# A change to a kernel

A Trainium2 kernel in Tile for eight cores. Each change is traced through the code before it is run; then its result is given, and at the end why.

## The reference

~~~python
import numpy as np
import jax
import jax.numpy as jnp
def _softmax(x, axis=-1):
    return jax.nn.softmax(x, axis=axis)
def _gelu(x):
    return jax.nn.gelu(x, approximate=True)
def _silu(x):
    return jax.nn.silu(x)
def _sigmoid(x):
    return jax.nn.sigmoid(x)
def _layernorm(x, axis=-1, eps=1e-05):
    m = jnp.mean(x, axis=axis, keepdims=True)
    v = jnp.var(x, axis=axis, keepdims=True)
    return (x - m) / jnp.sqrt(v + eps)
def _scatter_add(tgt, idx, src, axis=0):
    return tgt.at[idx].add(src)
def _segment_sum(src, seg, n):
    return jax.ops.segment_sum(src, seg, n)
kernel_name = 'mk_cond_resid_d2_seqx_r4_352840'
def setup_float32(seed: int=0):
    np.random.seed(seed)
    _w = jnp.asarray
    def _rec_inputs():
        import jax
        import jax.numpy as jnp
        _rk = jax.random.key(0)
        x = 8.748e-05 + 1 * jax.random.normal(jax.random.fold_in(_rk, 1), (4, 512, 512), jnp.float32)
        _lenS = 512 - jax.random.randint(jax.random.fold_in(_rk, 7), (4,), 0, max(1, 512 // 4) + 1, jnp.int32)
        _lenS2 = 512 - jax.random.randint(jax.random.fold_in(_rk, 8), (4,), 0, max(1, 512 // 4) + 1, jnp.int32)
        fside_BxSx1_0 = -0.00499425 + 1.0058 * jax.random.normal(jax.random.fold_in(_rk, 11), (4, 512, 1), jnp.float32)
        cond_2048 = 0.00513981 + 1.0024 * jax.random.normal(jax.random.fold_in(_rk, 12), (4, 512), jnp.float32)
        return (x, fside_BxSx1_0, cond_2048)
    x, fside_BxSx1_0, cond_2048 = _rec_inputs()
    def _L0_cond_setup():
        import jax, jax.numpy as jnp
        import numpy as np
        G, N, K = (16, 512, 5120)
        key = jax.random.key(0)
        k1, k2, k3 = jax.random.split(key, 3)
        return {'emb_s': jax.random.normal(k1, (G, N, 1), dtype=jnp.float32), 'emb_t': jax.random.normal(k2, (G, 1, N), dtype=jnp.float32), 'attention_weights': jax.random.normal(k3, (G, N, N), dtype=jnp.float32), 'k': K}
    _L0_cond_all = _L0_cond_setup()
    _L0_cond_in = {k: v for k, v in _L0_cond_all.items() if k in ()}
    del _L0_cond_all
    def _L1_cond_setup():
        import jax, jax.numpy as jnp
        import numpy as np
        DIM = 512
        H = 16
        DH = 128
        INNER = H * DH
        MLP = 4 * DIM
        B, T = (2, 512)
        EPS = 1e-06
        def _ln(x):
            mu = jnp.mean(x, axis=-1, keepdims=True)
            var = jnp.var(x, axis=-1, keepdims=True)
            return (x - mu) * jax.lax.rsqrt(var + EPS)
        key = jax.random.key(0)
        ks = jax.random.split(key, 12)
        s = 0.02
        return {'x': jax.random.normal(ks[0], (B, T, DIM), jnp.float32), 'timestep_embed': jax.random.normal(ks[1], (B, DIM), jnp.float32), 'ada_w': jax.random.normal(ks[2], (DIM, 6 * DIM), jnp.float32) * s, 'ada_b': jnp.zeros((6 * DIM,), jnp.float32), 'qkv_w': jax.random.normal(ks[3], (DIM, 3 * INNER), jnp.float32) * s, 'qkv_b': jnp.zeros((3 * INNER,), jnp.float32), 'out_w': jax.random.normal(ks[4], (INNER, DIM), jnp.float32) * s, 'out_b': jnp.zeros((DIM,), jnp.float32), 'ffn_w1': jax.random.normal(ks[5], (DIM, MLP), jnp.float32) * s, 'ffn_b1': jnp.zeros((MLP,), jnp.float32), 'ffn_w2': jax.random.normal(ks[6], (MLP, DIM), jnp.float32) * s, 'ffn_b2': jnp.zeros((DIM,), jnp.float32)}
    _L1_cond_all = _L1_cond_setup()
    _L1_cond_in = {k: v for k, v in _L1_cond_all.items() if k in ('ada_w', 'ada_b', 'qkv_w', 'qkv_b', 'out_w', 'out_b', 'ffn_w1', 'ffn_b1', 'ffn_w2', 'ffn_b2')}
    del _L1_cond_all
    return {'x': x, 'fside_BxSx1_0': fside_BxSx1_0, 'cond_2048': cond_2048, 'L1_cond_ada_w': _L1_cond_in['ada_w'], 'L1_cond_ada_b': _L1_cond_in['ada_b'], 'L1_cond_qkv_w': _L1_cond_in['qkv_w'], 'L1_cond_qkv_b': _L1_cond_in['qkv_b'], 'L1_cond_out_w': _L1_cond_in['out_w'], 'L1_cond_out_b': _L1_cond_in['out_b'], 'L1_cond_ffn_w1': _L1_cond_in['ffn_w1'], 'L1_cond_ffn_b1': _L1_cond_in['ffn_b1'], 'L1_cond_ffn_w2': _L1_cond_in['ffn_w2'], 'L1_cond_ffn_b2': _L1_cond_in['ffn_b2']}
def reference_float32(x, fside_BxSx1_0, cond_2048, L1_cond_ada_w, L1_cond_ada_b, L1_cond_qkv_w, L1_cond_qkv_b, L1_cond_out_w, L1_cond_out_b, L1_cond_ffn_w1, L1_cond_ffn_b1, L1_cond_ffn_w2, L1_cond_ffn_b2):
    import jax
    import jax.numpy as jnp
    def _L0_cond_ref(emb_s, emb_t, attention_weights, k):
        import jax, jax.numpy as jnp
        import numpy as np
        G, N, K = (16, 512, 5120)
        g, n = (emb_s.shape[0], emb_s.shape[1])
        adj = emb_s * emb_t
        att = jax.nn.softmax(attention_weights, axis=-1) * (1.0 / np.sqrt(n).astype(np.float32))
        adj = adj * att
        diag = jnp.arange(n)
        adj = adj.at[:, diag, diag].set(-jnp.inf)
        flat = adj.reshape(g, n * n)
        _, idx = jax.lax.top_k(flat, k)
        rows = jnp.arange(g)[:, None]
        out = jnp.zeros((g, n * n), dtype=adj.dtype).at[rows, idx].set(1.0)
        return out.reshape(g, n, n)
    def _L1_cond_ref(x, timestep_embed, ada_w, ada_b, qkv_w, qkv_b, out_w, out_b, ffn_w1, ffn_b1, ffn_w2, ffn_b2):
        import jax, jax.numpy as jnp
        import numpy as np
        DIM = 512
        H = 16
        DH = 128
        INNER = H * DH
        MLP = 4 * DIM
        B, T = (2, 512)
        EPS = 1e-06
        def _ln(x):
            mu = jnp.mean(x, axis=-1, keepdims=True)
            var = jnp.var(x, axis=-1, keepdims=True)
            return (x - mu) * jax.lax.rsqrt(var + EPS)
        Bc, Tc, D = x.shape
        ada = (timestep_embed @ ada_w + ada_b)[:, None, :]
        shift1, scale1, gate1, shift2, scale2, gate2 = jnp.split(ada, 6, axis=-1)
        x1 = _ln(x) * (1.0 + scale1) + shift1
        qkv = (x1 @ qkv_w + qkv_b).reshape(Bc, Tc, 3, H, DH)
        q, k, v = (qkv[:, :, 0], qkv[:, :, 1], qkv[:, :, 2])
        scale = DH ** (-0.5)
        attn = jnp.einsum('bthd,bshd->bhts', q, k) * scale
        attn = jax.nn.softmax(attn, axis=-1)
        attn_out = jnp.einsum('bhts,bshd->bthd', attn, v).reshape(Bc, Tc, INNER)
        attn_out = attn_out @ out_w + out_b
        x = x + gate1 * attn_out
        x2 = _ln(x) * (1.0 + scale2) + shift2
        h = jax.nn.gelu(x2 @ ffn_w1 + ffn_b1, approximate=False)
        x = x + gate2 * (h @ ffn_w2 + ffn_b2)
        return x
    x = x + _L0_cond_ref(fside_BxSx1_0, cond_2048[:, None, :], x, 5120)
    x = x + _L1_cond_ref(x, cond_2048, L1_cond_ada_w, L1_cond_ada_b, L1_cond_qkv_w, L1_cond_qkv_b, L1_cond_out_w, L1_cond_out_b, L1_cond_ffn_w1, L1_cond_ffn_b1, L1_cond_ffn_w2, L1_cond_ffn_b2)
    return x
_drawn_inputs = setup_float32
def setup_float32(seed=0):
    import zlib
    import numpy as np
    out = dict(_drawn_inputs(seed))
    spreads = {'L1_cond_ada_b': (0.0, 0.363),
     'L1_cond_qkv_b': (0.0, 0.385),
     'L1_cond_out_b': (0.0, 0.359),
     'L1_cond_ffn_b1': (0.0, 0.672),
     'L1_cond_ffn_b2': (0.0, 0.361)}
    factors = {}
    for name, (base, spread) in spreads.items():
        noise = np.random.default_rng([zlib.crc32(name.encode()), seed]).standard_normal(out[name].shape)
        drawn = base * np.exp(spread * noise) if base else spread * noise
        out[name] = jnp.asarray(drawn.astype(out[name].dtype))
    for name, factor in factors.items():
        out[name] = (out[name] * factor).astype(out[name].dtype)
    return out
def setup_inputs():
    return {k: jnp.asarray(v).astype(jnp.bfloat16) for k, v in setup_float32(0).items()}
def reference(**inputs):
    out = reference_float32(**{k: v.astype(jnp.float32) for k, v in inputs.items()})
    return jax.tree.map(lambda v: v.astype(jnp.bfloat16), out)
~~~

## The kernel

This version passes the check below.

~~~python
from concourse import mybir
import concourse.bass as bass
from concourse.libnrt import PhysicalAddress, logical_to_physical_core_id, get_dma_mask_from_physical
dt = mybir.dt
F32, BF, I32 = dt.float32, dt.bfloat16, dt.int32
A = mybir.AluOpType
ACT = mybir.ActivationFunctionType
X = mybir.AxisListType.X
POOL, SP, DVE, ACTE, PE = (getattr(mybir.EngineType, n) for n in ("Pool", "SP", "DVE", "Activation", "PE"))
H = 8
SCALE = 128.0 ** -0.5
BIG = -3.0e38
K_TOP = 5120.0
NK = 64
NT = 16
KUP = 45.0
HALF = 30.0
WARM1, WARM2 = 5, 9
GEL = 0.64
EST = 4.744 / 512.0 ** 3
def input_shard_spec():
    b = ("core_a", "core_b")
    return {
        "x": (b, None, None),
        "fside_BxSx1_0": (b, None, None),
        "cond_2048": (b, None),
        "L1_cond_out_w": ("hbm", None),
    }
def _peer(arm, r):
    lg = arm.logical - arm.logical % 8 + r
    ph = logical_to_physical_core_id(lg, arm.node_id_4, trn_type="TRN2")
    pa = PhysicalAddress.from_phys(ph)
    return dict(pid=pa.pnc, routing_id=pa.rid, dma_engine_mask=get_dma_mask_from_physical(arm.pa.phys, ph))
def kernel(tc, ins, outs):
    nc = tc.nc
    out = outs[0]
    ins = {k: t[tuple(slice(None) for _ in t.shape)] for k, t in ins.items()}
    from contextlib import ExitStack
    with ExitStack() as es:
        pool = es.enter_context(tc.sbuf_pool(name="sb", bufs=1))
        wk = es.enter_context(tc.sbuf_pool(name="wk", bufs=3))
        psS = es.enter_context(tc.psum_pool(name="psS", bufs=3))
        psT = es.enter_context(tc.psum_pool(name="psT", bufs=1))
        psO = es.enter_context(tc.psum_pool(name="psO", bufs=2))
        psQ = es.enter_context(tc.psum_pool(name="psQ", bufs=2))
        recv = pool.tile([128, 2, 512], BF, name="recv")
        al = pool.tile([128, 2, 8, 512], BF, name="al")
        xb = pool.tile([128, 4, 512], BF, name="xb")
        vec8 = pool.tile([16, 128], BF, name="vec8")
        vec = pool.tile([64, 128], BF, name="vec")
        rows = pool.tile([128, 4, 512], BF, name="rows")
        tb = pool.tile([128, 512], BF, name="tb")
        wada = pool.tile([128, 4, 3072], BF, name="wada")
        wqkv = pool.tile([128, 4, 3, 1024], BF, name="wqkv")
        wo = pool.tile([128, 8, 512], BF, name="wo")
        w1 = pool.tile([128, 4, 2048], BF, name="w1")
        w2 = pool.tile([128, 16, 512], BF, name="w2")
        x_in = ins["x"][0]
        fs = ins["fside_BxSx1_0"].flatten().rearrange("(j p) -> j p", p=128)
        qw = ins["L1_cond_qkv_w"].rearrange("(k p) (t n) -> p k t n", p=128, t=3)
        qb = ins["L1_cond_qkv_b"].rearrange("(t h p) -> t h p", t=3, p=128)
        ab = ins["L1_cond_ada_b"].rearrange("(r p) -> r p", p=128)
        wa = ins["L1_cond_ada_w"].rearrange("(k p) n -> p k n", p=128)
        for arm in tc.SwitchCoreId([SP], n=128):
            hf = arm.logical % 2
            o0, o1 = hf * 256, (1 - hf) * 256
            nc.sync.dma_start(out=xb[:, 0:2, :], in_=x_in[o0:o0 + 256].rearrange("(j p) m -> p j m", p=128))
            nc.sync.dma_start(out=xb[:, 2:4, :], in_=x_in[o1:o1 + 256].rearrange("(j p) m -> p j m", p=128))
            nc.sync.dma_start(out=vec8[0:2, :], in_=fs[hf * 2:hf * 2 + 2])
            nc.sync.dma_start(out=vec8[2:4, :], in_=fs[2 - hf * 2:4 - hf * 2])
            nc.sync.dma_start(out=vec8[4:8, :], in_=ins["cond_2048"].flatten().rearrange("(j p) -> j p", p=128))
            nc.sync.dma_start(out=vec8[8:16, :], in_=ab[0:8])
            nc.sync.dma_start(out=tb[:], in_=ins["cond_2048"][0].partition_broadcast(128))
            nc.sync.dma_start(out=wada[:, :, 0:1024], in_=wa[:, :, 0:1024])
            for t in (2, 0, 1):
                nc.sync.dma_start(out=wqkv[:, :, t, :], in_=qw[:, :, t, hf * 1024:hf * 1024 + 1024])
            for t in (0, 2):
                nc.sync.dma_start(out=vec[t * 8:t * 8 + 8, :], in_=qb[t, hf * 8:hf * 8 + 8])
            nc.sync.dma_start(out=vec[8:16, :], in_=ab[12:20])
            nc.sync.dma_start(out=vec[24:40, :], in_=ins["L1_cond_ffn_b1"].rearrange("(r p) -> r p", p=128))
            nc.sync.dma_start(out=wada[:, :, 1024:3072], in_=wa[:, :, 1024:3072])
            nc.sync.dma_start(out=rows[:, 0, :], in_=ab[8:12].flatten().partition_broadcast(128))
            nc.sync.dma_start(out=rows[:, 1, :], in_=ab[20:24].flatten().partition_broadcast(128))
            nc.sync.dma_start(out=rows[:, 2, :], in_=ins["L1_cond_out_b"].partition_broadcast(128))
            nc.sync.dma_start(out=rows[:, 3, :], in_=ins["L1_cond_ffn_b2"].partition_broadcast(128))
            nc.sync.dma_start(out=w2[:], in_=ins["L1_cond_ffn_w2"].rearrange("(k p) n -> p k n", p=128))
            nc.sync.dma_start(out=wo[:], in_=ins["L1_cond_out_w"].rearrange("(h p) n -> p h n", p=128))
            nc.sync.dma_start(out=w1[:], in_=ins["L1_cond_ffn_w1"].rearrange("(k p) n -> p k n", p=128))
        onesf = pool.tile([128, 128], F32, name="onesf")
        onesb = pool.tile([128, 128], BF, name="onesb")
        ident = pool.tile([128, 128], BF, name="ident")
        nc.vector.memset(onesb[:], 1.0)
        nc.vector.memset(onesf[:], 1.0)
        nc.gpsimd.affine_select(out=ident[:], in_=onesb[:], pattern=[[-1, 128]], compare_op=A.is_equal, fill=0.0, base=0, channel_multiplier=1)
        iot = pool.tile([128, NK], F32, name="iot")
        ioti = pool.tile([128, NK], I32, name="ioti")
        nc.gpsimd.iota(ioti[:], pattern=[[1, NK]], base=1, channel_multiplier=0)
        nc.gpsimd.tensor_copy(iot[:], ioti[:])
        cst = pool.tile([128, 4], F32, name="cst")
        nc.vector.memset(cst[:, 0:1], 1e-6)
        nc.vector.memset(cst[:, 1:2], -0.5)
        nc.vector.memset(cst[:, 2:3], K_TOP - 131072.0 - 0.5)
        nc.scalar.preload_act_table_set("natural_log_exp_and_others")
        wz = pool.tile([128, 512], BF, name="wz")
        nc.vector.memset(wz[:], 0.0)
        own = pool.tile([128, 2], F32, name="own")
        for arm in tc.SwitchCoreId([POOL], n=128):
            for h in range(2):
                nc.gpsimd.memset(own[:, h:h + 1], BIG if arm.logical % 2 == h else 0.0)
        ms = es.enter_context(ExitStack())
        ms.enter_context(tc.manual_schedule(engines={DVE, ACTE, PE}))
        sm = pool.tile([128, 44], F32, name="sm")
        Z, cn, nmx = sm[:, 0:4], sm[:, 4:8], sm[:, 8:12]
        (thb, tha, nthb, hi, ssum, ssum2, st, st2, hi2, Rk, base, m1, lo1, m2, tau, e1, e2, e3) = (sm[:, i:i + 1] for i in range(12, 30))
        abst = sm[:, 30:32]
        ss = sm[:, 36:39]
        dum = psS.tile([128, 512], F32, name="dum", tag="s")
        def keep_warm(n):
            for _ in range(n):
                nc.tensor.matmul(dum[:], ident[:], wz[:], start=True, stop=True)
        tps = psT.tile([128, 2, 4, 128], BF, name="tps", tag="t")
        pv = psO.tile([128, 16], BF, name="pv", tag="o")
        sf = pool.tile([128, 16], F32, name="sf")
        v8 = pool.tile([128, 4], BF, name="v8")
        condT = v8[:]
        E = pool.tile([128, 4, 512], F32, name="E", tag="t0")
        adj = pool.tile([128, 4, 512], F32, name="adj", tag="t1")
        kk = pool.tile([128, 2, 4, 512], BF, name="kk", tag="t4")
        mk = pool.tile([128, 2, 4, 512], BF, name="mk", tag="t5")
        z = pool.tile([128, 4, 512], F32, name="z", tag="t6")
        mh = pool.tile([128, 2, 2, 256], BF, name="mh")
        mq = pool.tile([128, 2, 2, 128], BF, name="mq")
        nm0 = pool.tile([128, 4], F32, name="nm0")
        th = pool.tile([128, 1], F32, name="th")
        G = pool.tile([128, NK], F32, name="G")
        def rowmax(g):
            J = slice(2 * g, 2 * g + 2)
            nc.vector.tensor_tensor(mh[:, g], xb[:, J, 0:256], xb[:, J, 256:512], A.max)
            nc.vector.tensor_tensor(mq[:, g], mh[:, g, :, 0:128], mh[:, g, :, 128:256], A.max)
            nc.vector.tensor_reduce(nmx[:, J], mq[:, g], X, A.max, negate=True)
            for j in (2 * g, 2 * g + 1):
                nc.scalar.activation(E[:, j, :], xb[:, j, :], ACT.Exp, bias=nmx[:, j:j + 1], accum_out=Z[:, j:j + 1])
        def adjrow(j):
            nc.vector.scalar_tensor_tensor(adj[:, j, :], E[:, j, :], cn[:, j:j + 1], tb[:], A.mult, A.mult)
        pcol = psO.tile([128, 1], F32, name="pcol", tag="o")
        def count(j):
            nc.vector.tensor_scalar(mk[:, 0, j, :], adj[:, j, :], th[:], None, A.is_ge)
            for c in range(4):
                nc.tensor.matmul(pcol[:], mk[:, 0, j, c * 128:c * 128 + 128], onesb[:, 0:1], start=(j + c == 0), stop=(j + c == 6))
        def mean0(j):
            xc = wk.tile([128, 512], BF, name="xc", tag="p")
            nc.scalar.activation(xc[:], xb[:, j, :], ACT.Copy, scale=-1.0 / 512, accum_out=nm0[:, j:j + 1])
        rowmax(0)
        nc.tensor.transpose(pv[:], vec8[:], ident[0:16, 0:16])
        nc.vector.tensor_copy(sf[:], pv[:])
        nc.vector.tensor_copy(v8[:], sf[:, 4:8])
        nc.vector.tensor_reduce(abst, sf[:, 0:8].rearrange("p (a b) -> p a b", a=2), X, A.add, apply_absolute_value=True)
        pe = psO.tile([128, 2], F32, name="pe", tag="o")
        nc.tensor.matmul(pe[:], onesf[:], abst, start=True, stop=True)
        rowmax(1)
        for arm in tc.SwitchCoreId([POOL], n=128):
            for j in range(4):
                c = ((j + 2 * (arm.logical % 2)) % 4) * 128
                nc.gpsimd.affine_select(out=E[:, j, c:c + 128], in_=E[:, j, c:c + 128], pattern=[[-1, 128]], compare_op=A.not_equal, fill=0.0, base=0, channel_multiplier=1)
        nc.gpsimd.tensor_tensor(E[:, 3, :], E[:, 3, :], tb[:], A.mult)
        nc.vector.reciprocal(cn[:, 0:2], Z[:, 0:2])
        nc.vector.tensor_tensor(cn[:, 0:2], cn[:, 0:2], sf[:, 0:2], A.mult)
        adjrow(0)
        nc.vector.reciprocal(cn[:, 2:4], Z[:, 2:4])
        adjrow(1)
        nc.vector.tensor_tensor(cn[:, 2:4], cn[:, 2:4], sf[:, 2:4], A.mult)
        pes = sm[:, 32:34]
        nc.vector.tensor_copy(pes, pe[:])
        adjrow(2)
        nc.vector.tensor_scalar(th[:], pes[:, 0:1], pes[:, 1:2], EST, A.mult, A.mult)
        mean0(0)
        nc.scalar.activation(adj[:, 3, :], E[:, 3, :], ACT.Copy, scale=cn[:, 3:4])
        nc.gpsimd.tensor_scalar(thb, th[:], GEL / K_TOP, None, A.mult)
        nc.gpsimd.tensor_scalar(tha, th[:], 1.0 - (K_TOP - KUP) * GEL / K_TOP, None, A.mult)
        nc.gpsimd.tensor_scalar(nthb, thb, -1.0, None, A.mult)
        nc.gpsimd.tensor_scalar(st, thb, 2.0 * HALF / NK, None, A.mult)
        nc.gpsimd.tensor_scalar(st2, st, 1.0 / NK, None, A.mult)
        nc.gpsimd.tensor_scalar(G[:], iot[:], st, None, A.mult)
        ada = pool.tile([128, 16], F32, name="ada")
        pas = pool.tile([128, 16], F32, name="pas")
        shb = pool.tile([128, 8], BF, name="shb")
        def cond_cols(i0):
            pa = psS.tile([128, 8], F32, name="pa", tag="s")
            for i in range(8):
                col = (i + i0 * 3 // 2) * 128
                for k in range(4):
                    nc.tensor.matmul(pa[:, i:i + 1], wada[:, k, col:col + 128], condT[:, k:k + 1], start=(k == 0), stop=(k == 3))
            return pa
        pa0 = cond_cols(0)
        nc.scalar.activation(pas[:, 0:8], pa0[:], ACT.Copy)
        nc.gpsimd.tensor_tensor(ada[:, 0:8], pas[:, 0:8], sf[:, 8:16], A.add)
        nc.gpsimd.tensor_scalar(ada[:, 4:8], ada[:, 4:8], 1.0, None, A.add)
        nc.gpsimd.tensor_copy(shb[:, 0:4], ada[:, 0:4])
        count(0)
        count(1)
        count(2)
        count(3)
        for j in range(1, 4):
            mean0(j)
        ccol = pool.tile([128, 1], BF, name="ccol")
        nc.vector.tensor_copy(ccol[:], pcol[:])
        pc = psO.tile([128, 1], F32, name="pc", tag="o")
        nc.tensor.matmul(pc[:], onesb[:], ccol[:], start=True, stop=True)
        nc.vector.tensor_scalar(hi, pc[:], thb, tha, A.mult, A.add)
        pbq = psS.tile([128, 16], F32, name="pbq", tag="s")
        pbs = pool.tile([128, 16], F32, name="pbs")
        def shifted(t, o):
            for h in range(8):
                for k in range(4):
                    nc.tensor.matmul(pbq[:, o + h:o + h + 1], wqkv[:, k, t, h * 128:h * 128 + 128], shb[:, k:k + 1], start=(k == 0), stop=(k == 3))
        shifted(2, 8)
        keep_warm(WARM1)
        for i, J in enumerate((slice(3, 4), slice(2, 3), slice(0, 2))):
            nc.scalar.activation(kk[:, 1, J, :], adj[:, J, :], ACT.Sign, scale=-1.0, bias=hi, accum_out=ss[:, i:i + 1])
        c24 = pool.tile([128, 24], F32, name="c24")
        c8 = pool.tile([128, 8], F32, name="c8")
        nc.vector.scalar_tensor_tensor(z[:, 0:2, :], adj[:, 0:2, :], hi, adj[:, 0:2, :], A.is_lt, A.mult)
        for j in (3, 2):
            nc.gpsimd.tensor_tensor(z[:, j, :], kk[:, 1, j, :], adj[:, j, :], A.mult)
        nc.gpsimd.tensor_scalar(hi2, thb, -(HALF + 0.5), hi, A.mult, A.add)
        nc.vector.max(c24[:, 0:8], z[:, 0:2, :])
        nc.vector.max(c24[:, 8:16], z[:, 3, :])
        nc.vector.max(c24[:, 16:24], z[:, 2, :])
        nc.vector.max(c8[:], c24[:])
        T = pool.tile([128, 2, NK], F32, name="T")
        cmp = pool.tile([128, 2, 8, NK], BF, name="cmp")
        pf = psO.tile([128, 1], F32, name="pf", tag="o")
        for i in range(3):
            nc.tensor.matmul(pf[:], onesf[:], ss[:, i:i + 1], start=(i == 0), stop=(i == 2))
        nc.scalar.activation(Rk, pf[:], ACT.Identity, scale=0.5, bias=cst[:, 2:3])
        nc.scalar.activation(base, Rk, ACT.Identity, scale=nthb, bias=hi2)
        nc.scalar.activation(T[:, 0, :], G[:], ACT.Identity, bias=base)
        nc.gpsimd.tensor_scalar(e1, Rk, 0.0, None, A.is_lt)
        nc.gpsimd.tensor_scalar(e2, hi, 0.0, None, A.is_le)
        nc.gpsimd.tensor_tensor(e2, e1, e2, A.add)
        shifted(0, 0)
        nc.scalar.activation(pbs[:], pbq[:], ACT.Copy)
        for k in range(4):
            nc.scalar.activation(wqkv[:, k, 2, :], wqkv[:, k, 2, :], ACT.Copy, scale=ada[:, 4 + k:5 + k])
        bad8 = pool.tile([128, 1], BF, name="bad8")
        badi = pool.tile([128, 1], I32, name="badi")
        pb8 = psQ.tile([128, 1], F32, name="pb8", tag="q")
        for rd, (mm, nlo, stp, off) in enumerate(((m1, lo1, st, base), (m2, tau, st2, lo1))):
            pk = psO.tile([128, NK], F32, name="pk", tag="o")
            nc.vector.tensor_tensor(cmp[:, rd], T[:, rd, :].unsqueeze(1).to_broadcast([128, 8, NK]), c8[:].unsqueeze(2).to_broadcast([128, 8, NK]), A.is_le)
            for i in range(8):
                nc.tensor.matmul(pk[:], onesb[:], cmp[:, rd, i, :], start=(i == 0), stop=(i == 7))
            for k in (2 * rd, 2 * rd + 1):
                nc.vector.tensor_scalar(wqkv[:, k, 0, :], wqkv[:, k, 0, :], ada[:, 4 + k:5 + k], None, A.mult)
            if rd == 1:
                nc.vector.tensor_scalar(e3, m1, 0.5, e2, A.is_lt, A.add)
                nc.vector.tensor_tensor(bad8[:], c8[:, 7:8], lo1, A.is_ge)
                nc.tensor.matmul(pb8[:], onesb[:], bad8[:], start=True, stop=True)
            jk = wk.tile([128, NK], BF, name="jk", tag="jk")
            nc.vector.tensor_scalar(jk[:], pk[:], Rk, None, A.is_ge, A.add, accum_out=mm)
            nc.vector.tensor_scalar(nlo, mm, stp, off, A.mult, A.add)
            if rd == 0:
                nc.vector.tensor_scalar(T[:, 1, :], iot[:], st2, lo1, A.mult, A.add)
        nc.vector.tensor_scalar(badi[:], pb8[:], e3, 0.5, A.add, A.is_gt)
        for k in range(4):
            nc.gpsimd.tensor_scalar(wqkv[:, k, 1, :], wqkv[:, k, 1, :], ada[:, 4 + k:5 + k], 1.0, A.mult, A.mult)
        keep_warm(WARM2)
        xp = pool.tile([128, 4, 512], F32, name="xp")
        lnw = pool.tile([128, 4, 8], F32, name="lnw")
        def mask(j):
            nc.vector.scalar_tensor_tensor(xp[:, j, :], adj[:, j, :], tau, xb[:, j, :], A.is_ge, A.add, accum_out=lnw[:, j, 0:1])
        mask(0)
        rv = nc.values_load(badi[0:1, 0:1], engines=[DVE], min_val=0, max_val=1)
        xw = pool.tile([128, 4, 32], F32, name="xw")
        wv = pool.tile([128, 8], F32, name="wv")
        with tc.If(rv), tc.tile_critical(name="slow_topk"):
            V, D = nc.vector, nc.vector.drain
            lo_, t_, s_ = (wv[:, i:i + 1] for i in range(3))
            xa, xt, xg, xx = (xw[:, i, :] for i in range(4))
            dneg = z[:, 0, 0:256].rearrange("p (h c) -> p h c", h=2)
            def quads(op):
                D()
                V.transpose(xt, xa)
                D()
                V.tensor_reduce(t_, xt, X, op)
                D()
                for q in range(4):
                    V.tensor_copy(xg[0:32, q:q + 1], wv[32 * q:32 * q + 32, 1:2])
                D()
                V.tensor_reduce(wv[0:32, 1:2], xg[0:32, 0:4], X, op)
                D()
            def spread(n, op, dst):
                V.tensor_copy(xt[0:32, :], wv[0:32, 1:2].to_broadcast([32, 32]))
                D()
                V.transpose(xx[0:32, :], xt[0:32, :])
                D()
                V.tensor_reduce(wv[0:32, 3:4], xx[0:32, 0:n], X, op)
                D()
                for q in range(4):
                    V.tensor_copy(wv[32 * q:32 * q + 32, dst:dst + 1], wv[0:32, 3:4])
                D()
            V.memset(xw[:], 0.0)
            D()
            for h in range(2):
                V.tensor_scalar(dneg[:, h, :], ident[:], own[:, h:h + 1], None, A.mult)
            V.tensor_reduce(xa[:, 0:1], adj[:].rearrange("p a b -> p (a b)"), X, A.max, apply_absolute_value=True)
            quads(A.max)
            spread(32, A.max, 4)
            for h in range(2):
                for j in range(4):
                    c = ((j + 2 * h) % 4) * 128
                    V.tensor_tensor(adj[:, j, c:c + 128], adj[:, j, c:c + 128], dneg[:, h, :], A.add)
                D()
            V.tensor_scalar(lo_, wv[:, 4:5], -1.0, None, A.mult)
            V.tensor_scalar(s_, wv[:, 4:5], 2.001 / NT, None, A.mult)
            D()
            with V.Fori(0, 9):
                V.tensor_scalar(T[:, 0, 0:NT], iot[:, 0:NT], 1.0, s_, A.subtract, A.mult)
                D()
                V.tensor_scalar(T[:, 0, 0:NT], T[:, 0, 0:NT], lo_, None, A.add)
                D()
                for k in range(NT):
                    V.tensor_scalar(mk[:, k % 2], adj[:], T[:, 0, k:k + 1], None, A.is_ge, A.add, accum_out=xa[:, k:k + 1])
                    if k % 2:
                        D()
                quads(A.add)
                V.tensor_scalar(wv[0:32, 1:2], wv[0:32, 1:2], K_TOP, None, A.is_ge)
                D()
                spread(NT, A.add, 5)
                V.tensor_scalar(wv[:, 5:6], wv[:, 5:6], 1.0, s_, A.subtract, A.mult)
                D()
                V.tensor_tensor(lo_, lo_, wv[:, 5:6], A.add)
                V.tensor_scalar(s_, s_, 1.0 / NT, None, A.mult)
                D()
            V.tensor_copy(tau, lo_)
            D()
            mask(0)
        def biases():
            pv2 = psO.tile([128, 40], BF, name="pv2", tag="o")
            nc.tensor.transpose(pv2[:], vec[0:40, :], ident[0:40, 0:40])
            nc.scalar.activation(bias[:], pv2[:], ACT.Copy)
            nc.gpsimd.tensor_tensor(bias[:, 0:8], bias[:, 0:8], pbs[:, 0:8], A.add)
            nc.gpsimd.tensor_tensor(bias[:, 16:24], bias[:, 16:24], pbs[:, 8:16], A.add)
        bias = pool.tile([128, 40], F32, name="bias")
        gate = pool.tile([128, 2, 512], BF, name="gate")
        gb = pool.tile([128, 2, 512], F32, name="gb")
        condB = pool.tile([128, 4, 128], BF, name="condB")
        nc.gpsimd.tensor_copy(condB[:], condT.unsqueeze(2).to_broadcast([128, 4, 128]))
        def gates():
            for g in range(2):
                pg = psQ.tile([128, 512], F32, name="pg", tag="q")
                for k in range(4):
                    nc.tensor.matmul(pg[:], condB[:, k, :], wada[:, k, 1024 + g * 1536:1536 + g * 1536], start=(k == 0), stop=(k == 3))
                nc.vector.tensor_tensor(gate[:, g, :], pg[:], rows[:, g, :], A.add)
                nc.gpsimd.tensor_tensor(gb[:, g, :], rows[:, 2 + g, :], gate[:, g, :], A.mult)
        def fold2(h):
            nc.vector.tensor_tensor(w2[:, h, :], w2[:, h, :], gate[:, 1, :], A.mult)
        x1T = pool.tile([128, 4, 512], BF, name="x1T", tag="t3")
        v = pool.tile([128, 4, 1024], BF, name="v", tag="t4")
        def stats(j):
            L = [lnw[:, j, i:i + 1] for i in range(8)]
            sq = wk.tile([128, 512], BF, name="sq", tag="p")
            nc.scalar.activation(sq[:], xp[:, j, :], ACT.Square, bias=nm0[:, j:j + 1], accum_out=L[1])
            nc.gpsimd.tensor_scalar(L[2], L[0], 1.0 / 512, None, A.mult)
            nc.vector.tensor_scalar(L[3], L[0], 1.0 / 512, nm0[:, j:j + 1], A.mult, A.add)
            nc.vector.scalar_tensor_tensor(L[4], L[3], L[3], cst[:, 0:1], A.mult, A.subtract, reverse1=True)
            nc.scalar.activation(L[5], L[1], ACT.Ln, scale=1.0 / 512, bias=L[4])
            nc.scalar.activation(L[6], L[5], ACT.Exp, scale=-0.5)
        def xhat(j):
            xh = wk.tile([128, 512], BF, name="xh", tag="xh")
            nc.vector.tensor_scalar(xh[:], xp[:, j, :], lnw[:, j, 2:3], lnw[:, j, 6:7], A.subtract, A.mult)
            pt = tps[:, j % 2]
            for k in range(4):
                nc.tensor.transpose(pt[:, k, :], xh[:, k * 128:k * 128 + 128], ident[:])
            return pt
        def evac(j, pt):
            nc.vector.tensor_copy(x1T[:, :, j * 128:j * 128 + 128], pt)
        def values(j):
            for g in range(2):
                pq = psQ.tile([128, 512], F32, name="pq", tag="q")
                for k in range(4):
                    nc.tensor.matmul(pq[:], x1T[:, k, j * 128:j * 128 + 128], wqkv[:, k, 2, g * 512:g * 512 + 512], start=(k == 0), stop=(k == 3))
                if g and j > 1:
                    nc.vector.tensor_copy(v[:, j, g * 512:g * 512 + 512], pq[:])
                else:
                    nc.scalar.activation(v[:, j, g * 512:g * 512 + 512], pq[:], ACT.Copy)
        stats(0)
        mask(1)
        stats(1)
        p0 = xhat(0)
        mask(2)
        stats(2)
        evac(0, p0)
        p1 = xhat(1)
        mask(3)
        stats(3)
        values(0)
        evac(1, p1)
        p2 = xhat(2)
        values(1)
        evac(2, p2)
        p3 = xhat(3)
        values(2)
        evac(3, p3)
        values(3)
        biases()
        ms.close()
        ms = es.enter_context(ExitStack())
        ms.enter_context(tc.manual_schedule(engines={DVE, ACTE, PE, POOL}))
        qT = pool.tile([128, H, 512], BF, name="qT", tag="t6")
        kT = pool.tile([128, H, 512], BF, name="kT", tag="t5")
        aT = pool.tile([128, H, 512], BF, name="aT", tag="t1")
        pend = {}
        def qk(h, t, k0, k1):
            if k0 == 0:
                pend[t] = psQ.tile([128, 512], F32, name="pq", tag="q")
            pq = pend[t]
            for k in range(k0, k1):
                nc.tensor.matmul(pq[:], wqkv[:, k, t, h * 128:h * 128 + 128], x1T[:, k, :], start=(k == 0), stop=(k == 3))
        def qk_evac(h, t):
            if t == 0:
                nc.scalar.activation(qT[:, h, :], pend[t][:], ACT.Identity, bias=bias[:, h:h + 1])
            else:
                nc.scalar.activation(kT[:, h, :], pend[t][:], ACT.Copy, scale=SCALE)
        ORDER = [(h, j) for h in range(H) for j in (2, 3, 0, 1)]
        N = len(ORDER)
        sps, pts, pTs, nms, ps_, pns, os_ = {}, {}, {}, {}, {}, {}, {}
        def score(i):
            h, j = ORDER[i]
            sps[i] = psS.tile([128, 512], F32, name="s", tag="s")
            nc.tensor.matmul(sps[i][:], qT[:, h, j * 128:j * 128 + 128], kT[:, h, :], start=True, stop=True)
        def smax(i):
            nms[i] = wk.tile([128, 3], F32, name="nm", tag="nm")
            nc.vector.tensor_reduce(nms[i][:, 0:1], sps[i][:], X, A.max, negate=True)
        def sexp(i):
            p = wk.tile([128, 512], BF, name="p", tag="p")
            nc.scalar.activation(p[:], sps[i][:], ACT.Exp, bias=nms[i][:, 0:1], accum_out=nms[i][:, 1:2])
            pns[i] = wk.tile([128, 512], BF, name="pn", tag="pn")
            ps_[i] = p
        def norm(i):
            nc.vector.reciprocal(nms[i][:, 2:3], nms[i][:, 1:2])
            nc.gpsimd.tensor_scalar(pns[i][:], ps_[i][:], nms[i][:, 2:3], 1.0, A.mult, A.mult)
        def trans(i):
            pts[i] = tps[:, i % 2]
            for c in range(4):
                nc.tensor.transpose(pts[i][:, c, :], pns[i][:, c * 128:c * 128 + 128], ident[:])
        def tevac(i):
            pTs[i] = wk.tile([128, 4, 128], BF, name="pT", tag="pT")
            nc.vector.tensor_copy(pTs[i][:], pts[i])
        def av(i):
            h, j = ORDER[i]
            os_[i] = psO.tile([128, 128], F32, name="o", tag="o")
            for c in range(4):
                nc.tensor.matmul(os_[i][:], v[:, c, h * 128:h * 128 + 128], pTs[i][:, c, :], start=(c == 0), stop=(c == 3))
        def oevac(i):
            h, j = ORDER[i]
            nc.scalar.activation(aT[:, h, j * 128:j * 128 + 128], os_[i][:], ACT.Identity, bias=bias[:, 16 + h:17 + h])
        cc = es.enter_context(tc.collective(replica_groups=[list(range(8))], shared_outs=[recv[:], al[:]], sems=5))
        snd = pool.tile([128, 2, 512], BF, name="snd")
        xs = pool.tile([128, 2, 512], F32, name="xs")
        xr = pool.tile([128, 2, 512], F32, name="xr")
        def wide(slot):
            n = slot - 2
            if n % 2 or not 0 <= n < 24:
                return
            n //= 2
            c = slice((n % 2) * 256, (n % 2) * 256 + 256)
            n //= 2
            g, j = n // 3, n % 3 - 1
            if j < 0:
                nc.gpsimd.tensor_tensor(gb[:, g, c], rows[:, 2 + g, c], gate[:, g, c], A.mult)
            else:
                nc.gpsimd.tensor_tensor((xr if g else xs)[:, j, c], xp[:, j, c], gb[:, g, c], A.add)
        outp = {}
        def out_part(name, tile, h0, h1, last):
            if h0 == 0:
                outp[name] = psQ.tile([128, 512], F32, name=name, tag="q")
            for h in range(h0, h1):
                nc.tensor.matmul(outp[name][:], aT[:, h, tile * 128:tile * 128 + 128], wo[:, h, :], start=(h == 0), stop=(last and h == 7))
        def exchange(j):
            if j:
                nc.vector.tensor_copy(snd[:, j, :], outp["po%d" % (2 + j)][:])
            else:
                nc.scalar.activation(snd[:, j, :], outp["po%d" % (2 + j)][:], ACT.Copy)
            for arm in tc.SwitchCoreId([POOL], n=128):
                pr = _peer(arm, (arm.logical % 8) ^ 1)
                cc.remote_dma(recv[:, j, :], snd[:, j, :], remote_sem=cc.sems[4 * j], **pr)
        qk(0, 0, 0, 4)
        qk_evac(0, 0)
        qk(0, 1, 0, 4)
        qk_evac(0, 1)
        pa1 = cond_cols(8)
        nc.scalar.activation(pas[:, 8:16], pa1[:], ACT.Copy)
        nc.gpsimd.tensor_tensor(ada[:, 8:16], pas[:, 8:16], bias[:, 8:16], A.add)
        nc.gpsimd.tensor_scalar(ada[:, 12:16], ada[:, 12:16], 1.0, None, A.add)
        for j in range(2):
            nc.gpsimd.tensor_scalar(nm0[:, j:j + 1], lnw[:, j, 2:3], -1.0, None, A.mult)
        score(0)
        smax(0)
        sexp(0)
        qk(1, 0, 0, 4)
        qk_evac(1, 0)
        score(1)
        smax(1)
        sexp(1)
        norm(0)
        gates()
        score(2)
        smax(2)
        norm(1)
        qk(1, 1, 0, 4)
        qk_evac(1, 1)
        out_jobs = [("po2", 2, 0, 2), ("po2", 2, 2, 4), ("po2", 2, 4, 7), ("po3", 3, 0, 2), ("po3", 3, 2, 5), ("po2", 2, 7, 8, "po3", 3, 5, 7), ("po3", 3, 7, 8)]
        for s in range(N + 1):
            if s + 2 < N:
                sexp(s + 2)
            if s < N:
                trans(s)
                tevac(s)
            if s + 3 < N:
                score(s + 3)
                smax(s + 3)
            if s + 2 < N:
                norm(s + 2)
            if s >= 1:
                av(s - 1)
            if s and s % 2 == 0 and s <= 24:
                qk_evac((s - 1) // 4 + 2, (s - 1) % 4 // 2)
            if s >= 1:
                oevac(s - 1)
            if s < 24:
                qk(s // 4 + 2, s % 4 // 2, s % 2 * 2, s % 2 * 2 + 2)
            elif s >= 25 and s - 25 < len(out_jobs):
                jb = out_jobs[s - 25]
                for a in range(0, len(jb), 4):
                    out_part(jb[a], jb[a + 1], jb[a + 2], jb[a + 3], True)
                if s == 30:
                    exchange(0)
                if s == 31:
                    exchange(1)
            h = s // 4
            if s % 4 == 1 and h < H:
                nc.vector.tensor_tensor(wo[:, h, :], wo[:, h, :], gate[:, 0, :], A.mult)
            if s % 4 == 3 and h < 7:
                fold2(h)
            wide(s)
        for j in range(2):
            cc.wait_inc(cc.sems[4 * j], 16, acquire=[recv[:, j, :]])
        late = pool.tile([128, 2, 1024], BF, name="late", tag="t5")
        x2T = [pool.tile([128, 2, 256], BF, name="x2T%d" % i, tag="t%d" % (4 + 2 * i)) for i in range(2)]
        y = late[:, 1, :].rearrange("p (j m) -> p j m", j=2)
        x2 = pool.tile([128, 2, 512], F32, name="x2", tag="t3")
        hT = pool.tile([128, 16, 256], BF, name="hT", tag="t0")
        mv = pool.tile([128, 2, 8], F32, name="mv")
        def post_sum(j, po):
            L = [mv[:, j, i:i + 1] for i in range(8)]
            nc.vector.scalar_tensor_tensor(x2[:, j, :], po[:], 1.0, xs[:, j, :], A.mult, A.add, accum_out=L[0])
        def post_sq(j):
            L = [mv[:, j, i:i + 1] for i in range(8)]
            sq = wk.tile([128, 512], BF, name="sq2", tag="p")
            nc.scalar.activation(sq[:], x2[:, j, :], ACT.Square, bias=nm0[:, j:j + 1], accum_out=L[1])
        def post_mean(j):
            L = [mv[:, j, i:i + 1] for i in range(8)]
            nc.vector.tensor_scalar(L[2], L[0], 1.0 / 512, None, A.mult)
            nc.vector.tensor_scalar(L[3], L[0], 1.0 / 512, nm0[:, j:j + 1], A.mult, A.add)
            nc.vector.scalar_tensor_tensor(L[4], L[3], L[3], cst[:, 0:1], A.mult, A.subtract, reverse1=True)
        def post_var(j):
            L = [mv[:, j, i:i + 1] for i in range(8)]
            nc.vector.tensor_scalar(L[5], L[1], 1.0 / 512, L[4], A.mult, A.add)
            nc.gpsimd.tensor_tensor(L[6], L[5], cst[:, 1:2], A.pow)
        def post_hat(j):
            L = [mv[:, j, i:i + 1] for i in range(8)]
            xh = wk.tile([128, 512], BF, name="xg", tag="xh")
            nc.vector.tensor_scalar(xh[:], x2[:, j, :], L[2], L[6], A.subtract, A.mult)
            return xh
        def post_t(j, xh):
            pt = tps[:, j % 2]
            for k in range(4):
                nc.tensor.transpose(pt[:, k, :], xh[:, k * 128:k * 128 + 128], ident[:])
            for k in range(4):
                dst = x2T[k % 2][:, k // 2, j * 128:j * 128 + 128]
                sc, sh = ada[:, 12 + k:13 + k], ada[:, 8 + k:9 + k]
                if k % 2:
                    nc.scalar.activation(dst, pt[:, k, :], ACT.Identity, scale=sc, bias=sh)
                else:
                    nc.vector.tensor_scalar(dst, pt[:, k, :], sc, sh, A.mult, A.add)
        def ffn1(j, g0, g1):
            for f in range(g0 * 4, g1 * 4, 4):
                ph = psS.tile([128, 4, 128], F32, name="ph", tag="s")
                for i in range(4):
                    for k in range(4):
                        nc.tensor.matmul(ph[:, i, :], w1[:, k, (f + i) * 128:(f + i) * 128 + 128], x2T[k % 2][:, k // 2, j * 128:j * 128 + 128], start=(k == 0), stop=(k == 3))
                for i in range(4):
                    nc.scalar.activation(hT[:, f + i, j * 128:j * 128 + 128], ph[:, i, :], ACT.Gelu, bias=bias[:, 24 + f + i:25 + f + i])
        outr = out[:, :, :].flatten().rearrange("(r j p m) -> p j r m", r=8, j=2, p=128)
        def send(i, j, c0, c1):
            for arm in tc.SwitchCoreId([POOL], n=128):
                r = arm.logical % 8
                base = arm.logical - r
                if r:
                    cc.remote_dma(al[:, j, r, c0:c1], y[:, j, c0:c1], remote_sem=cc.sems[1 + i], **_peer(arm, 0))
        def store(i, j, c0, c1):
            for arm in tc.SwitchCoreId([POOL], n=128):
                r = arm.logical % 8
                base = arm.logical - r
                if r == 0:
                    n = 0
                    me = logical_to_physical_core_id(base, arm.node_id_4, trn_type="TRN2")
                    for q in range(1, 8):
                        ph = logical_to_physical_core_id(base + q, arm.node_id_4, trn_type="TRN2")
                        n += bin(get_dma_mask_from_physical(ph, me)).count("1")
                    cc.wait_inc(cc.sems[1 + i], n, acquire=[al[:, j, :, c0:c1]])
            for arm in tc.SwitchCoreId([SP], n=128):
                if arm.logical % 8 == 0:
                    nc.sync.dma_start(out=outr[:, j, 0, c0:c1], in_=y[:, j, c0:c1])
                    nc.sync.dma_start(out=outr[:, j, 1:8, c0:c1], in_=al[:, j, 1:8, c0:c1])
        def ffn2(j, c0, c1):
            py = psQ.tile([128, c1 - c0], F32, name="py", tag="q")
            for f in range(16):
                nc.tensor.matmul(py[:], hT[:, f, j * 128:j * 128 + 128], w2[:, f, c0:c1], start=(f == 0), stop=(f == 15))
            nc.vector.tensor_tensor(y[:, j, c0:c1], py[:], xs[:, j, c0:c1], A.add)
        nc.scalar.activation(mv[:, 0, 7:8], aT[:, 7, 255:256], ACT.Gelu)
        def add_recv(j):
            nc.tensor.matmul(outp["po%d" % j][:], ident[:], recv[:, j, :], start=False, stop=True)
        out_part("po0", 0, 0, 8, False)
        out_part("po1", 1, 0, 4, False)
        add_recv(0)
        out_part("po1", 1, 4, 8, False)
        add_recv(1)
        p0, p1 = outp["po0"], outp["po1"]
        for h in range(7, 12):
            fold2(h)
        post_sum(0, p0)
        post_sq(0)
        post_mean(0)
        post_var(0)
        fold2(12)
        h0 = post_hat(0)
        post_sum(1, p1)
        post_t(0, h0)
        post_sq(1)
        post_mean(1)
        post_var(1)
        ffn1(0, 0, 1)
        h1 = post_hat(1)
        post_t(1, h1)
        for j in range(2):
            nc.gpsimd.tensor_tensor(xs[:, j, :], xr[:, j, :], x2[:, j, :], A.add)
        for h in range(13, 16):
            fold2(h)
        ffn1(0, 1, 4)
        ffn2(0, 0, 512)
        send(0, 0, 0, 512)
        ffn1(1, 0, 4)
        store(0, 0, 0, 512)
        ffn2(1, 0, 256)
        send(1, 1, 0, 256)
        ffn2(1, 256, 512)
        send(2, 1, 256, 512)
        store(1, 1, 0, 256)
        store(2, 1, 256, 512)
~~~

## The check

Each version is built for the chip and then run in the instruction-level simulator with its race detector on. The run must end, and the outputs must be finite and agree with the reference within bounds. A version can fail by a data race, a semaphore race, a deadlock, NaN or inf, wrong values, a read of memory that it has not written, or a refusal by the build. The simulator fills memory that was never written with NaN and refuses most reads of bytes that still belong to an earlier tile. Tile gives a tile its slot at its first write; tiles of one tag take their slots in the order in which the code first writes them, while other ready work may be reordered; a deadlock over slots is found when the kernel is built. The race detector takes semaphore waits and drains, with what follows from them, as order. Queue order serves between TensorE's matmuls and transposes, except in the row-tile case below; on another engine it does not order a compute instruction's write after an earlier compute instruction's read, whatever the distance. It also counts as data races, when nothing orders them, two engines on one PSUM bank and 32-partition quadrant, reads included; two matmuls from different row tiles of one tiling mode into one bank and quadrant; and two Pool instructions in which different Q7 cores both read or both write the same 16 partitions, the cores being counted from each operand's start partition. A wait on an engine's compute instruction covers its earlier compute instructions. Most reads of SBUF or PSUM bytes last written under another tensor's name are refused, padding included.

## Change 1, to the kernel above

~~~diff
--- before.py
+++ after.py
@@ -422,7 +422,8 @@
                 nc.scalar.activation(qT[:, h, :], pend[t][:], ACT.Identity, bias=bias[:, h:h + 1])
             else:
                 nc.scalar.activation(kT[:, h, :], pend[t][:], ACT.Copy, scale=SCALE)
-        ORDER = [(h, j) for h in range(H) for j in (2, 3, 0, 1)]
+        ORDER = [(h, j) for h in range(H - 2) for j in (2, 3, 0, 1)]
+        ORDER += [(h, j) for g in ((2, 3), (0, 1)) for h in (H - 2, H - 1) for j in g]
         N = len(ORDER)
         sps, pts, pTs, nms, ps_, pns, os_ = {}, {}, {}, {}, {}, {}, {}
         def score(i):
@@ -485,6 +486,9 @@
             for arm in tc.SwitchCoreId([POOL], n=128):
                 pr = _peer(arm, (arm.logical % 8) ^ 1)
                 cc.remote_dma(recv[:, j, :], snd[:, j, :], remote_sem=cc.sems[4 * j], **pr)
+        def add_recv(j):
+            cc.wait_inc(cc.sems[4 * j], 16, acquire=[recv[:, j, :]])
+            nc.tensor.matmul(outp["po%d" % j][:], ident[:], recv[:, j, :], start=False, stop=True)
         qk(0, 0, 0, 4)
         qk_evac(0, 0)
         qk(0, 1, 0, 4)
@@ -510,7 +514,13 @@
         norm(1)
         qk(1, 1, 0, 4)
         qk_evac(1, 1)
-        out_jobs = [("po2", 2, 0, 2), ("po2", 2, 2, 4), ("po2", 2, 4, 7), ("po3", 3, 0, 2), ("po3", 3, 2, 5), ("po2", 2, 7, 8, "po3", 3, 5, 7), ("po3", 3, 7, 8)]
+        qk(2, 0, 0, 4)
+        jobs = {
+            22: (("po2", 2, 0, 2),), 23: (("po2", 2, 2, 4),), 24: (("po2", 2, 4, 6),), 25: (("po3", 3, 0, 2),),
+            26: (("po2", 2, 6, 7), ("po3", 3, 2, 4)), 27: (("po3", 3, 4, 6),),
+            28: (("po3", 3, 6, 7), ("po2", 2, 7, 8)), 29: (("po0", 0, 0, 2), ("po3", 3, 7, 8)), 30: (("po0", 0, 2, 6),),
+            31: (("po1", 1, 0, 2), ("po0", 0, 6, 8)), 32: (("po1", 1, 2, 8),),
+        }
         for s in range(N + 1):
             if s + 2 < N:
                 sexp(s + 2)
@@ -524,28 +534,27 @@
                 norm(s + 2)
             if s >= 1:
                 av(s - 1)
-            if s and s % 2 == 0 and s <= 24:
-                qk_evac((s - 1) // 4 + 2, (s - 1) % 4 // 2)
+            if s % 2 == 0 and s <= 22:
+                qk_evac((s + 1) // 4 + 2, (s + 1) % 4 // 2)
             if s >= 1:
                 oevac(s - 1)
-            if s < 24:
-                qk(s // 4 + 2, s % 4 // 2, s % 2 * 2, s % 2 * 2 + 2)
-            elif s >= 25 and s - 25 < len(out_jobs):
-                jb = out_jobs[s - 25]
-                for a in range(0, len(jb), 4):
-                    out_part(jb[a], jb[a + 1], jb[a + 2], jb[a + 3], True)
-                if s == 30:
-                    exchange(0)
-                if s == 31:
-                    exchange(1)
+            if s < 22:
+                P = s + 2
+                qk(P // 4 + 2, P % 4 // 2, P % 2 * 2, P % 2 * 2 + 2)
+            for name, tile, h0, h1 in jobs.get(s, ()):
+                out_part(name, tile, h0, h1, tile > 1)
+            if s in (28, 29):
+                exchange(s - 28)
+            if s == 31:
+                add_recv(0)
+            if s == 32:
+                add_recv(1)
             h = s // 4
             if s % 4 == 1 and h < H:
                 nc.vector.tensor_tensor(wo[:, h, :], wo[:, h, :], gate[:, 0, :], A.mult)
             if s % 4 == 3 and h < 7:
                 fold2(h)
             wide(s)
-        for j in range(2):
-            cc.wait_inc(cc.sems[4 * j], 16, acquire=[recv[:, j, :]])
         late = pool.tile([128, 2, 1024], BF, name="late", tag="t5")
         x2T = [pool.tile([128, 2, 256], BF, name="x2T%d" % i, tag="t%d" % (4 + 2 * i)) for i in range(2)]
         y = late[:, 1, :].rearrange("p (j m) -> p j m", j=2)
@@ -575,15 +584,16 @@
             return xh
         def post_t(j, xh):
             pt = tps[:, j % 2]
+            pt = (pt, psO.tile([128, 4, 128], BF, name="pt2", tag="o"))
             for k in range(4):
-                nc.tensor.transpose(pt[:, k, :], xh[:, k * 128:k * 128 + 128], ident[:])
+                nc.tensor.transpose(pt[k % 2][:, k, :], xh[:, k * 128:k * 128 + 128], ident[:])
             for k in range(4):
                 dst = x2T[k % 2][:, k // 2, j * 128:j * 128 + 128]
                 sc, sh = ada[:, 12 + k:13 + k], ada[:, 8 + k:9 + k]
                 if k % 2:
-                    nc.scalar.activation(dst, pt[:, k, :], ACT.Identity, scale=sc, bias=sh)
+                    nc.scalar.activation(dst, pt[1][:, k, :], ACT.Identity, scale=sc, bias=sh)
                 else:
-                    nc.vector.tensor_scalar(dst, pt[:, k, :], sc, sh, A.mult, A.add)
+                    nc.vector.tensor_scalar(dst, pt[0][:, k, :], sc, sh, A.mult, A.add)
         def ffn1(j, g0, g1):
             for f in range(g0 * 4, g1 * 4, 4):
                 ph = psS.tile([128, 4, 128], F32, name="ph", tag="s")
@@ -620,14 +630,9 @@
                 nc.tensor.matmul(py[:], hT[:, f, j * 128:j * 128 + 128], w2[:, f, c0:c1], start=(f == 0), stop=(f == 15))
             nc.vector.tensor_tensor(y[:, j, c0:c1], py[:], xs[:, j, c0:c1], A.add)
         nc.scalar.activation(mv[:, 0, 7:8], aT[:, 7, 255:256], ACT.Gelu)
-        def add_recv(j):
-            nc.tensor.matmul(outp["po%d" % j][:], ident[:], recv[:, j, :], start=False, stop=True)
-        out_part("po0", 0, 0, 8, False)
-        out_part("po1", 1, 0, 4, False)
-        add_recv(0)
-        out_part("po1", 1, 4, 8, False)
-        add_recv(1)
         p0, p1 = outp["po0"], outp["po1"]
+        dum = psS.tile([128, 512], F32, name="dum2", tag="s")
+        keep_warm(3)
         for h in range(7, 12):
             fold2(h)
         post_sum(0, p0)
@@ -638,17 +643,18 @@
         h0 = post_hat(0)
         post_sum(1, p1)
         post_t(0, h0)
+        keep_warm(2)
         post_sq(1)
         post_mean(1)
         post_var(1)
-        ffn1(0, 0, 1)
+        ffn1(0, 0, 3)
         h1 = post_hat(1)
         post_t(1, h1)
         for j in range(2):
             nc.gpsimd.tensor_tensor(xs[:, j, :], xr[:, j, :], x2[:, j, :], A.add)
         for h in range(13, 16):
             fold2(h)
-        ffn1(0, 1, 4)
+        ffn1(0, 3, 4)
         ffn2(0, 0, 512)
         send(0, 0, 0, 512)
         ffn1(1, 0, 4)
~~~

### Trace

1. The hunks in order.
 - `ORDER`: the last two heads are reordered.
 - `add_recv`: moved up; it now contains `cc.wait_inc(cc.sems[4 * j], 16, ...)`.
 - `qk(2, 0, 0, 4)` added before the loop; psQ tag "q".
 - `jobs` replaces `out_jobs`; it touches aT, wo and psQ.
 - Loop: evacuation and `qk` indices shift by two trips; exchanges move to 28 and 29, `add_recv` to 31 and 32.
 - Waits after the loop removed.
 - `post_t`: odd k goes to a new psO tile `pt2`, tag "o".
 - `po0`/`po1` work after the loop removed; `dum2` (psS, tag "s") and `keep_warm` calls added.
 - `ffn1(0, …)` split at 3 instead of 1.

2. ORDER by index. 0..23 are heads 0..5 with j = 2,3,0,1. Then 24 (6,2), 25 (6,3), 26 (7,2), 27 (7,3), 28 (6,0), 29 (6,1), 30 (7,0), 31 (7,1). That is 32 distinct pairs, so N = 32 and all of aT is written.

3. The q/k pipeline. At s=0, `qk_evac((s + 1) // 4 + 2, (s + 1) % 4 // 2)` gives (2,0), the tile filled before the loop. Then P=2 gives `qk(2,1,0,2)`, and s=1 gives `qk(2,1,2,4)`. At s=2 the evacuation is (2,1) and P=4 starts (3,0). At s=10 the evacuation is 11//4+2=4, 3//2=1, so (4,1), filled at P=10,11 on trips 8,9. At s=21, P=23 ends (7,1); s=22 evacuates it. Is any head late for its score? Head 2 is index 8, scored at s=5, ready at 2. Head 6 is index 24, scored at s=21; (6,1) is evacuated at 18. Head 7 is index 26, scored at s=23; (7,1) is evacuated at 22. None is late.

4. psQ has two slots. `qk(1,1)` is evacuated before `qk(2,0)` begins. In the loop each even trip evacuates before the next tile starts. At s=22 `po2` takes the slot that (7,0) left; `po3` at s=25 takes that of (7,1), read at 22. `po0` at s=29 needs `po2`'s slot, whose last reader is the ScalarE copy in `exchange(0)` at s=28. `po1` at s=31 needs `po3`'s slot, read by VectorE in `exchange(1)` at s=29. Each release is earlier in program order than the claim, so no slot cycle forms.

5. Are the aT columns ready for each job? `oevac(s-1)` precedes the jobs in a trip. `po2` h=6 at s=26 needs index 24, done at 25. `po2` h=7 at s=28 needs index 26, done at 27. `po3` h=6 at 28 needs index 25, done at 26; h=7 at 29 needs index 27, done at 28. `po0` 6..7 at 31 needs 28 and 30; the latter is done by `oevac(30)` in that trip. `po1` 2..7 at 32 needs 31, done at 32. Each tile covers heads 0..7 once, start at h=0; `last` is `tile > 1`, so `po0`/`po1` end in `add_recv` with stop=True. Each is a 512-column fp32 bank of its own, so one tile's start cannot clear another's bits.

6. The other operand is wo. The unchanged fold is `if s % 4 == 1 and h < H: nc.vector.tensor_tensor(wo[:, h, :], wo[:, h, :], gate[:, 0, :], A.mult)` with h = s//4. It stands after the jobs in a trip. Folds: h=0 at s=1, h=5 at s=21, h=6 at s=25, h=7 at s=29. Uses of h=6: first at s=26, after its fold. Uses of h=7: `28: (("po3", 3, 6, 7), ("po2", 2, 7, 8))` reads `wo[:, 7, :]` at s=28, one trip before the fold. At s=29 `("po3", 3, 7, 8)` also runs before that trip's fold line. Does some other line scale head 7 in `po2` or `po3`? `exchange` only copies the tile to `snd`, and `add_recv` multiplies by `ident`. No line does. Before the change those products ran at s=30 and 31, after the fold.

7. Is this a race or a value fault? The accesses are tracked by Tile in program order, so the fold at s=29 is made to wait for the matmuls that read wo. It is ordered, and the matmuls read loaded, ungated weights. So the head 7 term sent to the peer lacks gate1. `po0` and `po1` at 31 and 32 read the folded wo, so only the received half is wrong; but every core receives, so all its 256 rows are touched.

8. Size of the error. Gate1 is cond @ ada_w + ada_b: about sqrt(512)·0.02 = 0.45 with bias spread 0.363, so near 0.58 rms around zero, replaced by 1. The scores are small, so attention averages and a head's output is mostly the value bias plus the shift term, about 0.47. Through 128 weights of 0.02 that is 0.47·0.226 = 0.11. The error is 0.11·(1 − gate), about 0.12 rms, on an output near 2x plus updates, about 2.3 rms: some 5%, and it also enters the second norm and the FFN. The bound is not printed, but this is well above bf16 rounding.

9. The receive waits. The removed waits came with `acquire=[recv[:, j, :]]`; the new `add_recv` has the same wait ahead of its matmul. The exchanges at 28 and 29 precede the waits at 31 and 32 on every core, and Pool has no `norm` after s=29 and no `wide` work after s=25. Both peers send before waiting, so there is no cycle.

10. `post_t`. Even k write and read `tps`, odd k write and read `pt2`: [128,4,128] bf16 is 1 KiB per partition, within a bank. Every slice read (k=0,2 and 1,3) is transposed first. The transposes keep a bf16 output from bf16 input. Separating the VectorE and ScalarE readers by bank is in line with the Trainium skill's page on PSUM, which calls two engines on one bank and quadrant a collision. The tag "o" slots are free once the last `oevac` has run.

11. `keep_warm` reads the enclosing `dum`, now rebound to `dum2`, first written by its own matmul from `ident` and `wz`, both written. Its last use precedes the first `ph`, so three `ph` tiles fit tag "s". `ffn1(0,0,3)` needs x2T of j=0 only, complete after `post_t(0)`.

12. Weighing: the schedule, slots and waits close. The premature use of `wo[:, 7, :]` at s=28 and 29 occurs on every schedule and gives finite but ungated terms. The forecast is wrong values; the remaining doubt is only whether the bound tolerates roughly 5%.

Verdict before the run: it gives wrong values (chance of passing: 6 in 100).

### Result

The version gave wrong values.

~~~text
AssertionError: relative error 6.216922e-02 > 2e-2
assert 0.06216922252345645 < 0.02
~~~

## Trying a fix

Step 6 found this fault: `po2` and `po3` use `wo[:, 7, :]` at s=28 and 29, ahead of its fold. The measured 0.0622 against 2e-2 fits step 8's estimate. With this job table, a repair must scale head 7 before its first read at s=28; moving only that fold keeps both early exchanges.

~~~diff
--- before.py
+++ after.py
@@ -551,6 +551,8 @@
                 add_recv(1)
             h = s // 4
-            if s % 4 == 1 and h < H:
+            if s % 4 == 1 and h < H - 1:
                 nc.vector.tensor_tensor(wo[:, h, :], wo[:, h, :], gate[:, 0, :], A.mult)
+            if s == 26:
+                nc.vector.tensor_tensor(wo[:, 7, :], wo[:, 7, :], gate[:, 0, :], A.mult)
             if s % 4 == 3 and h < 7:
                 fold2(h)
~~~

Heads 0 to 6 still fold at s=1 to 25, and head 7 folds once at s=26, before its uses at 28, 29, 31 and 32. No head is folded twice, and `wo` and `gate` are both ready by then. No tile, slot or semaphore is added. The remaining risk is a second fault behind the value error, such as a race in the moved receive waits or in `pt2`; those paths close in the recount. Chance of passing: 91 in 100.

The patched version passed the check.

The run confirms that, with this job table, head 7 of `wo` must be scaled before its first read at s=28, and it uncovers no second fault; the patched version was not run on a chip. The patch cures the fault: it moves one fold from s=29 to s=26 and leaves the job table, the early exchanges and the folds of heads 0 to 6 as the change had them. It gives up no part of the change. The printed code shows no other slice of `wo` read before its fold.

## Why change 1 failed

A weight scaled in place must be scaled before its first read that needs the scaled weight. Tile keeps the accesses in program order, but that order is no help when the program puts the read first. A chip would be harmed too: by the code it would multiply by the same ungated weights.

In the original kernel the same fold line was safe, because `out_jobs` used head 7 only at s=30 and 31.

The trace in hindsight. Steps 6 and 7 decided it and hold: the first places the reads before the fold, the second rules out a race and limits the damage to the received half. Step 8 was an estimate made without the bound. The patched version keeps the new `ORDER`, the job table, the receive waits and the `post_t` split of steps 2 to 5, 9 and 10, so those closed doubts hold in the simulator.

To carry over. When consumers of a weight that is scaled in place inside a loop are moved to earlier trips, list for each slice the trip that scales it and the first trip that reads it, counting the order of statements within a trip; ordered accesses alone do not make the value right.
